# A change to a kernel

A Trainium2 kernel in raw Bass. Each change is traced through the code before it is run; then its result is given, and at the end why.

## The inputs

From the reference program:

~~~python
kernel_name = 'mk_prb_d1_jaxref_r8_866db7'
~~~

The reference program's inputs, by name, type and shape:

~~~text
L0_attn_x: float32 [8, 512, 128]
L0_attn_w_qkv: float32 [128, 3072]
L0_attn_w_out: float32 [1024, 128]
L0_attn_b_out: float32 [128]
L0_attn_logit_scale: float32 [16, 1, 1]
L0_ffn_Wqkv: float32 [6, 128, 3072]
L0_ffn_q_scale: float32 [6, 64]
L0_ffn_k_scale: float32 [6, 64]
L0_ffn_Wo: float32 [6, 1024, 128]
L0_ffn_ln_g: float32 [6, 128]
L0_ffn_ln_b: float32 [6, 128]
L0_ffn_W1: float32 [6, 128, 682]
L0_ffn_b1: float32 [6, 682]
L0_ffn_W2: float32 [6, 341, 128]
L0_ffn_b2: float32 [6, 128]
~~~

## The kernel

This version passes the check below. Parts that the changes do not touch are left out, as marked.

~~~python
from contextlib import ExitStack
import numpy as np
import concourse.bass as bass
from concourse import mybir
P = 128
ALU = mybir.AluOpType
ACT = mybir.ActivationFunctionType
F32 = mybir.dt.float32
I32 = mybir.dt.int32
BF16 = mybir.dt.bfloat16
X = mybir.AxisListType.X
DIM = 128
H, DH = 16, 64
PAIRS = H // 2
INNER = H * DH
WIN = 32
KEYS = 2 * WIN
SEQ = 512
NU = SEQ // P
NW = P // WIN
# ... lines 21 to 24 left out
FH = int(DIM * 4 * 2 / 3)
CH = [P, P, FH - 2 * P]
NC = len(CH)
ONES_ROW = 96
# ... lines 29 to 32 left out
def build(nc, x_in, consts, a_logit, a_bout, a_wqk, a_wv, a_wo, l_wqk, l_wv, l_wo, l_scale, l_w1, l_w2, l_small, out):
    NB = x_in.shape[0]
    L = l_w1.shape[0]
    NBLK = NB * NU
    x_dram = x_in.rearrange("b (k p) d -> p (b k) d", p=P)
    out_dram = out.rearrange("b (k p) d -> b p k d", p=P)
    with ExitStack() as ctx:
        def sb(name, shape, dt=F32):
            return ctx.enter_context(nc.sbuf_tensor(name, shape, dt))
        credits = {}
        def sem(name, credit=0):
            s = ctx.enter_context(nc.semaphore(name))
            credits[name] = (s, credit)
            return s
        def at(name, n):
            return n + credits[name][1]
# ... lines 49 to 51 left out
        xsT = sb("xsT", [P, WIN + SEQ + 1])
        xdup = sb("xdup", [P, NW, 2, KEYS])
        xw = sb("xw", [P, NU, NW, DIM])
        qk = sb("qk", [P, 2 * INNER])
        sq = sb("sq", [P, 2 * INNER])
        t12 = sb("t12", [P, 4 * INNER])
        qn = sb("qn", [P, 2 * INNER])
        qT = sb("qT", [P, PAIRS, P])
        kpad = sb("kpad", [P, H, WIN + SEQ])
        es = sb("es", [P, INNER])
        pn = sb("pn", [P, INNER])
        pT = sb("pT", [P, PAIRS, P])
# ... lines 64 to 67 left out
        mh = sb("mh", [P, H, DIM])
        cst = sb("cst", [P, P + 2 * KEYS])
        tab = sb("tab", [P, 2, NU, 2, DH])
        tabl = sb("tabl", [P, 2, NU, 2, DH])
        qks = sb("qks", [P, 2, DH])
        mask = sb("mask", [P, 2, H // 2, KEYS], BF16)
        identb = sb("identb", [P, P], BF16)
        onesd = sb("onesd", [P, P])
        ss = sb("ss", [P, 2 * H])
        c15 = sb("c15", [P, 2 * H])
        rn = sb("rn", [P, 2 * H])
        rt = sb("rt", [P, 2 * H])
        mx = sb("mx", [P, H])
        den = sb("den", [P, H])
        rden = sb("rden", [P, H])
# ... lines 83 to 99 left out
        w2 = sb("w2", [P, NC, DIM])
# ... lines 101 to 103 left out
        ident = cst[:, 0:P]
        t1 = t12[:, 0:2 * INNER]
        t2 = t12[:, 2 * INNER:4 * INNER]
        kflat = kpad[:].rearrange("p h c -> p (h c)")
        qTA = kflat[:, 0:PAIRS * SEQ].rearrange("p (h c) -> p h c", h=PAIRS)
        kTA = kflat[:, PAIRS * SEQ:2 * PAIRS * SEQ].rearrange("p (h c) -> p h c", h=PAIRS)
        pTA = t12[:].rearrange("p (s k q) -> p s k q", s=2, k=NU)
        eA = es[:].rearrange("p (s k) -> p s k", s=2)
        yA = y[:].rearrange("p h c -> p (h c)")
        xnb = pn[:, 0:SEQ]
        xnn = qT[:].rearrange("p h c -> p (h c)")[:, 0:SEQ]
        qkA, sqA = (qk[:], t1), (sq[:], t2)
        qnA = (qn[:], xw[:].rearrange("p u w d -> p (u w d)"))
        xnT = xsT[:, WIN:WIN + SEQ]
        fin = qk[:, 0:SEQ]
        fT = qk[:, SEQ:2 * SEQ]
        fdg = qk[:, 2 * SEQ:3 * SEQ]
        fd = sq[:, 0:SEQ]
        fsq = sq[:, SEQ:2 * SEQ]
        fxn = sq[:, 2 * SEQ:3 * SEQ]
        fg = t12[:, 0:2 * SEQ].rearrange("p (s c) -> p s c", s=2)
        ps = ctx.enter_context(nc.psum_tensor("ps", [P, 8 * 512], F32))
        def bank(n, w=1):
# ... lines 127 to 132 stand in the diff
        s_wf = sem("s_wf")
        s_wqs = sem("s_wqs")
        s_avg = sem("s_avg")
        s_mask = sem("s_mask")
        s_row = sem("s_row")
# ... lines 138 to 144 left out
        l_gs = sem("l_gs")
        l_rs = sem("l_rs")
# ... lines 147 to 174 left out
        a_ysb = sem("a_ysb")
        a_o = sem("a_o")
        a_b = sem("a_b")
        a_acc = sem("a_acc", 1)
        l_xin = sem("l_xin")
# ... lines 180 to 202 stand in the diff
        l_e = sem("l_e")
        l_den = sem("l_den")
        l_rd = sem("l_rd")
# ... lines 206 to 215 stand in the diff
        f_b = sem("f_b")
        f_bs = sem("f_bs")
        f_in = sem("f_in")
        f_xt = sem("f_xt", 1)
        f_T = sem("f_T")
# ... lines 221 to 229 left out
        f_h = sem("f_h", 2)
        f_o = sem("f_o", 2)
        f_x = sem("f_x", 2)
        s_fin = sem("s_fin")
        s_out = sem("s_out")
# ... lines 235 to 255 stand in the diff
            return ap.rearrange("p (h d) -> p h d", h=n)
        def newton(pool, done, count, root, half, tmp):
            for step in range(RS_POOL):
                to, a, b, op = ((tmp, root, root, ALU.mult), (tmp, tmp, half, ALU.mult),
                                (tmp, c15[:], tmp, ALU.subtract), (root, root, tmp, ALU.mult))[step % 4]
                if step:
                    pool.wait_ge(done, count * RS_POOL + step)
                nc.gpsimd.tensor_tensor(to, a, b, op).then_inc(done, 1)
        def rsqrt(src, dst, tmp, calls, pre, const):
# ... lines 265 to 270 left out
            link(nc.vector.tensor_scalar(src[1], src[0], const, None, pre))
            v = src[1]
            link(nc.vector.tensor_scalar(dst.bitcast(I32), v.bitcast(I32), -0.5, float(0x5F3759DF), ALU.mult, ALU.add))
            for _ in range(3):
                link(nc.vector.scalar_tensor_tensor(out=tmp, in0=dst, scalar=-0.5, in1=dst, op0=ALU.mult, op1=ALU.mult))
                link(nc.vector.tensor_tensor(tmp, tmp, v, ALU.mult))
                link(nc.vector.scalar_tensor_tensor(out=dst, in0=tmp, scalar=1.5, in1=dst, op0=ALU.add, op1=ALU.mult))
        block = ctx.enter_context(nc.Block())
        @block.sync
        def _(sp):
            for s, credit in credits.values():
                if credit:
                    sp.sem_inc(s, credit)
            sp.dma_start(cst[:], consts[:, 0:P + 2 * KEYS]).then_inc(s_ld, 16)
            sp.dma_start(sc[:], a_logit.partition_broadcast(P)).then_inc(s_ld, 16)
            sp.dma_start(boutb[:], a_bout.partition_broadcast(P)).then_inc(s_ld, 16)
            sp.dma_start(tab[:].rearrange("p a b c d -> p (a b c d)"), consts[:, P + 2 * KEYS:]).then_inc(s_ld, 16)
            for b in range(NB):
                sp.dma_start(acc[:, b * SEQ:(b + 1) * SEQ].rearrange("p (k d) -> p k d", k=NU),
                             x_dram[:, b * NU:(b + 1) * NU, :]).then_inc(s_ld, 16)
            def attention_weights(wqk_dram, wv_dram, wo_dram):
                sp.dma_start(wqk[:], wqk_dram).then_inc(s_wa, 16)
                sp.dma_start(wv[:].rearrange("p h d -> p (h d)"), wv_dram).then_inc(s_wa, 16)
                sp.dma_start(wo[:].rearrange("p h d -> p (h d)"), wo_dram).then_inc(s_wa, 16)
# ... lines 295 to 298 left out
            def ffn_weights(l):
                sp.dma_start(w1[:], layer_row(l_w1, l)).then_inc(s_wf, 16)
                sp.dma_start(w2[:].rearrange("p c d -> p (c d)"), layer_row(l_w2, l)).then_inc(s_wf, 16)
                sp.dma_start(sm[:], layer_row(l_small, l)).then_inc(s_wf, 16)
                sp.dma_start(qks[:].rearrange("p a d -> p (a d)"),
                             l_scale[bass.ds(l, 1)].rearrange("a n -> (a n)").partition_broadcast(P)).then_inc(s_wqs, 16)
            attention_weights(a_wqk, a_wv, a_wo)
            ffn_weights(0)
            sp.wait_ge(a_pj, 2 * NBLK)
            sp.wait_ge(s_m, 1)
# ... lines 309 to 315 stand in the diff
            with sp.Fori(0, NB) as b:
                sp.wait_ge(s_fin, b + 1)
                sp.dma_start(out_dram[bass.ds(b, 1)].rearrange("b p k d -> p (b k) d"),
                             x[:, bass.ds(b * SEQ, SEQ)].rearrange("p (k d) -> p k d", k=NU)).then_inc(s_out, 16)
            sp.wait_ge(s_out, 16 * NB)
        @block.gpsimd
        def _(pool):
            nc.gpsimd.memset(onesd[:], 1.0 / DIM).then_inc(s_avg, 1)
            nc.gpsimd.memset(c15[:], 1.5).then_inc(s_avg, 1)
            pool.wait_ge(s_avg, 2)
            with pool.Fori(0, NB) as b:
                pool.wait_ge(a_xn, b + 1)
                nc.gpsimd.tensor_copy(x[:, bass.ds(b * SEQ, SEQ)], xnn).then_inc(a_xcp, 1)
                for u in range(NU):
                    g = b * NU + u
                    pool.wait_ge(a_gs, g + 1)
                    newton(pool, a_rs, g, arn[:, u % 2], ass[:, u % 2], art[:, u % 2])
# ... lines 333 to 359 stand in the diff
        def _(act):
            act.wait_ge(s_ld, 16 * (4 + NB))
            act.activation(identb[:], ident, ACT.Copy).then_inc(s_mask, 1)
            for m in range(2):
                act.activation(mask[:, m], cst[:, P + m * KEYS:P + (m + 1) * KEYS].unsqueeze(1)
                               .to_broadcast([P, H // 2, KEYS]), ACT.Copy).then_inc(s_mask, 1)
# ... lines 366 to 368 left out
            def copy_tokens(b):
                act.wait_ge(a_xt, b + 1)
                act.activation(xnT, ps_x, ACT.Copy).then_inc(a_xtsb, 1)
            def attend(b, more):
                for u in range(NU + 2):
                    if u < NU:
                        g = b * NU + u
                        act.wait_ge(a_qn, at("a_qn", g - 1))
                        for i in range(2):
                            act.wait_ge(a_pj, g * 2 + (i + 1))
                            act.activation(qkA[u % 2][:, i * INNER:(i + 1) * INNER], (pool0, pool1)[i], ACT.Copy).then_inc(a_qk, 1)
                        act.wait_ge(a_qk, at("a_qk", g * 2 + 2))
                        act.activation(sqA[u % 2], qkA[u % 2], ACT.Square).then_inc(a_sq, 1)
                    if u >= 2:
                        g = b * NU + (u - 2)
                        for i in range(2):
                            act.wait_ge(a_t, at("a_t", g * 2 + (i + 1)))
                            act.activation((qTA, kTA)[i][:, :, (u - 2) * P:(u - 1) * P],
                                           (pool2, pool3)[i].rearrange("p (h c) -> p h c", h=PAIRS),
                                           ACT.Copy).then_inc(a_tsb, 1)
                act.wait_ge(a_xn, b + 1)
                act.activation(xnb, xnn, ACT.Copy).then_inc(a_xnb, 1)
                for n in range(TILES + 2 * NU):
# ... lines 392 to 398 left out
                    if 1 <= n <= TILES:
# ... lines 400 to 404 left out
                        act.activation(pTA[:, h % 2, :, qb * P:(qb + 1) * P],
                                       bank(2 + m % 2).rearrange("p (k q) -> p k q", k=NU), ACT.Copy).then_inc(a_ptsb, 1)
                    if n >= 2 * NU and n % NU == 0:
                        h = n // NU - 2
                        act.wait_ge(a_y, b * H + (h + 1))
                        act.activation(yA[:, (h % 2) * SEQ:(h % 2 + 1) * SEQ], bank(4 + h % 2), ACT.Copy).then_inc(a_ysb, 1)
                    if more and n == TILES + 1:
                        copy_tokens(b + 1)
            copy_tokens(0)
            with act.Fori(0, NB - 1) as b:
                attend(b, True)
            attend(NB - 1, False)
# ... lines 417 to 482 stand in the diff
                act.wait_ge(f_xt, at("f_xt", n))
                act.activation(fin, x[:, bass.ds(b * SEQ, SEQ)], ACT.Copy).then_inc(f_in, 1)
            def ffn_copy(n):
                act.wait_ge(f_xt, at("f_xt", n + 1))
                act.activation(fT[0:DH, :], bank(0)[0:DH, :], ACT.Copy)
                act.activation(fT[DH:P, 1:SEQ], bank(0)[DH:P, 0:SEQ - 1], ACT.Copy).then_inc(f_T, 1)
            def ffn_square(n):
                act.wait_ge(f_d, n + 1)
                act.activation(fsq, fd, ACT.Square).then_inc(f_sq, 1)
# ... lines 492 to 494 left out
                act.activation(fg[0:CH[c], c % 2], bank((5, 7, 5)[c])[0:CH[c], :], ACT.Gelu,
                               bias=b1s[0:CH[c], NC + c:NC + c + 1]).then_inc(f_g, 1)
            act.wait_ge(s_zero, 2)
            act.wait_ge(a_xcp, at("a_xcp", NB))
# ... lines 499 to 506 stand in the diff
                act.activation(fT[DH:P, 0:1], xsT[DH:P, 0:1], ACT.Copy)
                ffn_copy(l * NB)
                act.wait_ge(l_x, at("l_x", (l + 1) * NBLK))
                ffn_in(l * NB + 1, 1)
# ... lines 511 to 524 left out
                with act.Fori(0, NB - 3) as b:
# ... lines 526 to 529 left out
        def _(dve):
            def fold(n):
                dve.wait_ge(s_m, n + 1)
                nc.vector.tensor_copy(mh[:].rearrange("p h d -> p (h d)"), bank(2, 4)).then_inc(s_msb, 1)
            dve.wait_ge(s_ld, 16 * (4 + NB))
            nc.vector.tensor_scalar(sc[:], sc[:], MAX_LOG_SCALE, None, ALU.min).then_inc(s_sc, 1)
            nc.vector.memset(fh[DH:P, :, NC - 1], 0.0).then_inc(s_row, 1)
# ... lines 537 to 556 left out
            def normalize_tokens(b):
                tokens = acc[:, bass.ds(b * SEQ, SEQ)]
                dve.wait_ge(a_xcp, at("a_xcp", b))
                nc.vector.tensor_tensor(heads(xnn, NU), heads(tokens, NU),
                                        mv[:, bass.ds(b * NU, NU), 0:1].to_broadcast([P, NU, DIM]), ALU.subtract).then_inc(a_dev, 1)
                dve.wait_ge(a_dev, b + 1)
                nc.vector.tensor_tensor(heads(xnn, NU), heads(xnn, NU),
                                        rstd[:, bass.ds(b * NU, NU)].unsqueeze(2).to_broadcast([P, NU, DIM]),
                                        ALU.mult).then_inc(a_xn, 1)
            def attend(b, more):
                tokens = acc[:, bass.ds(b * SEQ, SEQ)]
                def norms(u):
                    g = b * NU + u
                    half = ass[:, u % 2]
                    dve.wait_ge(a_sq, g + 1)
                    nc.vector.tensor_reduce(half, heads(sqA[u % 2], 2 * H), X, ALU.add).then_inc(a_ss, 1)
                    dve.wait_ge(a_ss, g + 1)
                    nc.vector.tensor_scalar(half, half, NORM_FLOOR, 0.5, ALU.max, ALU.mult).then_inc(a_fl, 1)
                    dve.wait_ge(a_fl, g + 1)
                    nc.vector.tensor_scalar(arn[:, u % 2].bitcast(I32), half.bitcast(I32), -0.5,
                                            float(0x5F3759DF - (1 << 22)), ALU.mult, ALU.add).then_inc(a_gs, 1)
                def normalize(u):
# ... lines 579 to 581 left out
                    nc.vector.tensor_tensor(heads(qnA[v], 2 * H), heads(qkA[v], 2 * H),
                                            arn[:, v].unsqueeze(2).to_broadcast([P, 2 * H, DH]), ALU.mult).then_inc(a_qn, 1)
# ... lines 584 to 588 left out
                for n in range(TILES + 1):
                    if n < TILES:
                        h, i = n // NU, n % 4
                        dve.wait_ge(a_s, b * TILES + (n + 1))
                        nc.vector.tensor_reduce(amx[:, i:i + 1], bank(sbank[n % 3]), X, ALU.max).then_inc(a_mx, 1)
                        dve.wait_ge(a_mx, b * TILES + (n + 1))
                        nc.vector.tensor_scalar(anm[:, i:i + 1], amx[:, i:i + 1], sc[:, h:h + 1], -1.0,
                                                ALU.mult, ALU.mult).then_inc(a_nm, 1)
                    if n >= 1:
                        m, i = n - 1, (n - 1) % 4
                        dve.wait_ge(a_e, b * TILES + (m + 1))
                        nc.vector.reciprocal(ardn[:, i:i + 1], aden[:, i:i + 1]).then_inc(a_rd, 1)
                        dve.wait_ge(a_rd, b * TILES + (m + 1))
                        nc.vector.tensor_scalar(eA[:, m % 2], eA[:, m % 2], ardn[:, i:i + 1], None, ALU.mult).then_inc(a_p, 1)
# ... lines 603 to 605 left out
                nc.vector.tensor_tensor(tokens_b, tokens_b, boutb[:].unsqueeze(1).to_broadcast([P, NU, DIM]),
                                        ALU.add).then_inc(a_b, 1)
                dve.wait_ge(a_b, b + 1)
                dve.wait_ge(a_o, b + 1)
                nc.vector.tensor_tensor(tokens, tokens, ps_out, ALU.add).then_inc(a_acc, 1)
            normalize_tokens(0)
            with dve.Fori(0, NB - 1) as b:
# ... lines 613 to 615 left out
            def scale_tables(l):
                dve.wait_ge(s_wqs, (l + 1) * 16)
                nc.vector.tensor_tensor(tabl[:, 0].rearrange("p b c d -> p b (c d)"), tab[:, 0].rearrange("p b c d -> p b (c d)"),
                                        qks[:].rearrange("p c d -> p (c d)").unsqueeze(1).to_broadcast([P, NU, 2 * DH]),
                                        ALU.mult)
                for lo, hi in ((0, DH // 2), (DH // 2, 0)):
                    t = nc.vector.tensor_tensor(tabl[:, 1, :, :, lo:lo + DH // 2], tab[:, 1, :, :, lo:lo + DH // 2],
                                                qks[:, :, hi:hi + DH // 2].unsqueeze(1).to_broadcast([P, NU, 2, DH // 2]),
# ... lines 624 to 686 stand in the diff
                dve.wait_ge(f_b, l + 1)
                for half in range(2):
                    c0 = half * NC
                    nc.vector.tensor_tensor(b1s[:, c0:c0 + NC - 1], sm[:, 2 + c0:1 + c0 + NC], bank(1)[:, c0:c0 + NC - 1], ALU.add)
                    last = nc.vector.tensor_tensor(b1s[0:CH[-1], c0 + NC - 1:c0 + NC], sm[0:CH[-1], 1 + c0 + NC:2 + c0 + NC],
                                                   bank(1)[0:CH[-1], c0 + NC - 1:c0 + NC], ALU.add)
                last.then_inc(f_bs, 1)
                dve.wait_ge(f_bs, l + 1)
            def ffn_deviation(n):
                dve.wait_ge(f_mu, n + 1)
                dve.wait_ge(f_xn, at("f_xn", n))
                nc.vector.tensor_tensor(fd, fT, bank(1), ALU.subtract).then_inc(f_d, 1)
            def ffn_rstd(n):
                dve.wait_ge(f_var, n + 1)
                rsqrt((bank(2)[:, 0:NU], ss[:, 0:NU]), rn[:, 0:NU], rt[:, 0:NU], n + FIRST, ALU.add, EPS)
                dve.wait_ge(s_rs, (n + (FIRST + 1)) * RS)
                for k in range(NU):
                    dg = nc.vector.tensor_scalar(fdg[:, k * P:(k + 1) * P], ident, rn[:, k:k + 1], float(DIM),
                                                 ALU.mult, ALU.mult)
                dg.then_inc(f_dg, 1)
            def ffn_norm(n):
                dve.wait_ge(f_bc, n + 1)
                dve.wait_ge(f_u, at("f_u", n * NC))
                nc.vector.tensor_tensor(fxn, fd, bank(3), ALU.mult).then_inc(f_xn, 1)
            def ffn_gate(n, parity, c):
# ... lines 712 to 714 left out
                nc.vector.scalar_tensor_tensor(out=fh[0:CH[c], parity, c], in0=bank((4, 6, 4)[c])[0:CH[c], :],
                                               scalar=b1s[0:CH[c], c:c + 1], in1=fg[0:CH[c], c % 2],
                                               op0=ALU.add, op1=ALU.mult).then_inc(f_h, 1)
            def ffn_add(n, b):
                dve.wait_ge(f_o, at("f_o", n + 1))
                xb = x[:, bass.ds(b * SEQ, SEQ)]
                nc.vector.tensor_tensor(xb, xb, bank(6), ALU.add).then_inc(f_x, 1)
# ... lines 722 to 750 left out
            with dve.Fori(0, NB) as b:
                xb = x[:, bass.ds(b * SEQ, SEQ)]
                nc.vector.tensor_tensor(xb, xb, acc[:, bass.ds(b * SEQ, SEQ)], ALU.add).then_inc(s_fin, 1)
        @block.tensor
        def _(pe):
            def fold(n):
                pe.wait_ge(s_wa, (n + 1) * 48)
                for h in range(H):
                    rows = slice(h % 2 * DH, (h % 2 + 1) * DH)
# ... lines 760 to 763 left out
            def project(src, i, pool):
                for s in range(2):
                    m = nc.tensor.matmul(pool[:, s * 512:(s + 1) * 512], src,
                                         wqk[:, i * INNER + s * 512:i * INNER + (s + 1) * 512], start=True, stop=True)
                return m
            def transposes(i, pool, src):
                for a in range(PAIRS):
                    t = nc.tensor.transpose(pool[:, a * P:(a + 1) * P], src[:, i * INNER + a * P:i * INNER + (a + 1) * P], ident)
                return t
# ... lines 773 to 783 left out
            def attend(b, more):
                pe.wait_ge(a_xtsb, b + 1)
                for u in range(NU + 2):
                    if u < NU:
                        g = b * NU + u
                        pe.wait_ge(a_qk, at("a_qk", g * 2))
                        project(xnT[:, u * P:(u + 1) * P], 0, pool0).then_inc(a_pj, 1)
                        project(xnT[:, u * P:(u + 1) * P], 1, pool1).then_inc(a_pj, 1)
                    if u >= 2:
# ... lines 793 to 795 left out
                        transposes(0, pool2, qnA[u % 2]).then_inc(a_t, 1)
                        transposes(1, pool3, qnA[u % 2]).then_inc(a_t, 1)
                pe.wait_ge(a_tsb, at("a_tsb", (b + 1) * (2 * NU)))
                def scores(n):
                    h, qb = n // NU, n % NU
                    rows = slice(h % 2 * DH, (h % 2 + 1) * DH)
# ... lines 802 to 807 left out
                for n in range(TILES + 2 * NU + 1):
                    if n + 2 < TILES:
                        scores(n + 2)
                    if n < TILES:
# ... lines 812 to 814 left out
                        for k in range(NU):
                            t = nc.tensor.transpose(bank(2 + n % 2)[:, k * P:(k + 1) * P], eA[:, n % 2, k * P:(k + 1) * P], ident)
# ... lines 817 to 830 left out
                    if 0 <= h < H:
                        if k == 0:
                            pe.wait_ge(a_ysb, b * H + (h + 1))
                        m = nc.tensor.matmul(ps_out[:, k * DIM:(k + 1) * DIM], yA[:, h % 2 * SEQ + k * P:h % 2 * SEQ + (k + 1) * P],
                                             mh[:, slot(h)], start=(h == 0 and k == 0), stop=(h == H - 1), skip_group_check=True)
                        if h == H - 1 and k == NU - 1:
                            m.then_inc(a_o, 1)
            transpose_tokens(0)
# ... lines 839 to 933 stand in the diff
                for k in range(NU):
                    t = nc.tensor.transpose(bank(0)[:, k * P:(k + 1) * P], fin[:, k * P:(k + 1) * P], ident)
                t.then_inc(f_xt, 1)
            def ffn_mean(n):
# ... lines 938 to 947 left out
            def ffn_up(n, c):
# ... lines 949 to 954 left out
                for half in range(2):
                    m = nc.tensor.matmul(bank((4, 6, 4)[c] + half)[0:CH[c], :],
                                         w1s[:, half * FH + c * P:half * FH + c * P + CH[c]], fxn, start=True, stop=True)
                m.then_inc(f_u, 1)
            def ffn_down(n, parity, done):
                pe.wait_ge(f_h, at("f_h", done))
                for k in range(NU):
                    for c in range(NC):
                        rows = P if c < NC - 1 else ONES_ROW + 1
                        m = nc.tensor.matmul(bank(6)[:, k * DIM:(k + 1) * DIM], fh[0:rows, parity, c, k * P:(k + 1) * P],
                                             w2[0:rows, c], start=(c == 0), stop=(c == NC - 1))
                m.then_inc(f_o, 1)
# ... lines 967 to 975 stand in the diff
                    for c in range(NC):
                        col = half * NC + c
                        m = nc.tensor.matmul(bank(1)[0:CH[c], col:col + 1],
                                             w1[:, half * FH + c * P:half * FH + c * P + CH[c]], sm[:, 1:2], start=True, stop=True)
# ... lines 980 to 1001 left out
                with pe.Fori(0, NB // 2 - 2) as pair:
# ... lines 1003 to 1009 left out
def constants():
# ... lines 1011 to 1015 left out
    half = np.arange(0, DH, 2, dtype=np.float32)
# ... lines 1017 to 1033 left out
def kernel(**inputs):
# ... lines 1035 to 1047 left out
    for half in range(2):
        for c in range(NC):
            lo = half * FH + c * P
# ... lines 1051 to 1074 left out
~~~

## The check

Each version is built for the chip and then run in the instruction-level simulator with its race detector on. The run must end, and the outputs must be finite and agree with the reference within bounds. A version can fail by a data race, a semaphore race, a deadlock, NaN or inf, wrong values, a read of memory that it has not written, or a refusal by the build. The simulator fills memory that was never written with NaN and refuses most reads of bytes that still belong to an earlier tile.

## Change 1, to the kernel above

~~~diff
--- before.py
+++ after.py
@@ -127,6 +127,7 @@
             return ps[:, 512 * n:512 * (n + w)]
         pool0, pool1, pool2, pool3 = bank(0, 2), bank(2, 2), bank(4, 2), bank(6, 2)
         ps_out, ps_x = bank(6), bank(7)
+        ps_o = ps[:, 0:DIM]
         sbank = (0, 1, 7)
         s_ld = sem("s_ld")
         s_wa = sem("s_wa")
@@ -180,23 +181,22 @@
         l_xt = sem("l_xt", 2)
         l_xsT = sem("l_xsT")
         l_xdup = sem("l_xdup")
-        l_xw = sem("l_xw")
+        l_xw = sem("l_xw", 1)
         l_xwsb = sem("l_xwsb", 1)
         l_pq = sem("l_pq")
-        l_pk = sem("l_pk")
-        l_q = sem("l_q")
-        l_k = sem("l_k")
+        l_pk = sem("l_pk", 3)
         l_sqq = sem("l_sqq", 1)
-        l_sq = sem("l_sq", 1)
+        l_sqk = sem("l_sqk", 1)
         l_ss = sem("l_ss", 1)
-        l_rp = sem("l_rp", 2)
-        l_rot = sem("l_rot")
+        l_rq = sem("l_rq", 1)
+        l_rk = sem("l_rk", 1)
+        l_rotq = sem("l_rotq", 1)
+        l_rotk = sem("l_rotk", 1)
         l_qn = sem("l_qn", 1)
         l_tq = sem("l_tq")
         l_tk = sem("l_tk", 1)
         l_qT = sem("l_qT")
         l_kT = sem("l_kT")
-        l_kT2 = sem("l_kT2")
         l_s = sem("l_s", 1)
         l_mx = sem("l_mx")
         l_sub = sem("l_sub", 2)
@@ -206,10 +206,9 @@
         l_p = sem("l_p", 1)
         l_pt = sem("l_pt", 1)
         l_pT = sem("l_pT")
-        l_y0 = sem("l_y0")
-        l_y1 = sem("l_y1")
-        l_y0sb = sem("l_y0sb", 1)
-        l_y1sb = sem("l_y1sb", 3)
+        l_y = sem("l_y", 4)
+        l_y0sb = sem("l_y0sb", 2)
+        l_y1sb = sem("l_y1sb", 2)
         l_o = sem("l_o", 1)
         l_x = sem("l_x", 1)
         f_w = sem("f_w")
@@ -235,21 +234,23 @@
         def keys(odd, u):
             rows = slice(odd * DH, (odd + 1) * DH)
             return (kpad[rows].rearrange("p (a s) c -> p a s c", s=2)[:, :, odd, WIN + u * P:WIN + (u + 1) * P],
-                    pool1[rows].rearrange("p (h c) -> p h c", h=PAIRS))
+                    pool2[rows].rearrange("p (h c) -> p h c", h=PAIRS))
+        DEPTH = 5
         def layer_blocks(eng, l, turn, after_first=None):
             g0 = l * NBLK
-            for c in (-3, -2, -1):
-                turn(g0, 0, c, False)
-                if c == -3 and after_first:
+            for c in range(-DEPTH, 0):
+                turn(g0, 0, c, NBLK)
+                if c == -DEPTH and after_first:
                     after_first()
-            if NB > 1:
-                with eng.Fori(0, NB - 1) as b:
-                    for c in range(NU):
-                        turn(g0 + b * NU, b * NU, c, False)
-            for c in range(NU):
-                turn(g0 + (NB - 1) * NU, (NB - 1) * NU, c, True)
-        def stages(c, last):
-            return [c + k >= 0 and (not last or c + k < NU) for k in range(4)]
+            whole = NB - 2
+            with eng.Fori(0, whole) as b:
+                for c in range(NU):
+                    turn(g0 + b * NU, b * NU, c, NBLK)
+            for b in range(whole, NB):
+                for c in range(NU):
+                    turn(g0 + b * NU, b * NU, c, (NB - b) * NU)
+        def stages(c, left):
+            return [0 <= c + k < left for k in range(DEPTH + 1)]
         def slot(h):
             return h % 2 * PAIRS + h // 2
         def heads(ap, n):
@@ -309,7 +310,7 @@
             layer_attention_weights(0)
             if L > 1:
                 with sp.Fori(1, L) as l:
-                    sp.wait_ge(l_pk, l * NBLK)
+                    sp.wait_ge(l_pk, at("l_pk", l * NBLK))
                     layer_attention_weights(l)
                     sp.wait_ge(f_x, at("f_x", l * NB))
                     ffn_weights(l)
@@ -333,27 +334,25 @@
             pool.wait_ge(a_acc, at("a_acc", NB))
             nc.gpsimd.memset(xsT[:], 0.0).then_inc(s_zero, 1)
             nc.gpsimd.memset(kpad[:], 0.0).then_inc(s_zero, 1)
-            def turn(g, lb, c, last):
-                has = stages(c, last)
-                if has[2]:
-                    n = c + 2
-                    pool.wait_ge(l_q, g + (n + 1))
-                    pool.wait_ge(l_ss, at("l_ss", g + n))
-                    nc.gpsimd.tensor_tensor(sq[:, 0:INNER], qk[:, 0:INNER], qk[:, 0:INNER], ALU.mult).then_inc(l_sqq, 1)
-                    for i in range(2):
-                        half = slice(i * INNER, (i + 1) * INNER)
-                        pool.wait_ge(l_rp, at("l_rp", (g + n) * 2 + (i + 1)))
-                        rotated = nc.gpsimd.tensor_tensor(t1[:, half], t1[:, half], t2[:, half], ALU.add)
-                    rotated.then_inc(l_rot, 1)
-                    pool.wait_ge(l_rot, g + (n + 1))
-                    pool.wait_ge(l_gs, g + (n + 1))
-                    newton(pool, l_rs, g + n, rn[:], ss[:], rt[:])
+            def turn(g, lb, c, left):
+                has = stages(c, left)
+                if has[3]:
+                    n = c + 3
+                    pool.wait_ge(l_rq, at("l_rq", g + (n + 1)))
+                    nc.gpsimd.tensor_tensor(t1[:, 0:INNER], t1[:, 0:INNER], t2[:, 0:INNER], ALU.add).then_inc(l_rotq, 1)
                 if has[1]:
                     n = c + 1
                     pool.wait_ge(l_rd, g + (n + 1))
                     pool.wait_ge(l_pt, at("l_pt", g + n))
                     nc.gpsimd.tensor_tensor(heads(pn[:], H), heads(es[:], H),
                                             rden[:].unsqueeze(2).to_broadcast([P, H, KEYS]), ALU.mult).then_inc(l_p, 1)
+                if has[3]:
+                    n = c + 3
+                    pool.wait_ge(l_rk, at("l_rk", g + (n + 1)))
+                    nc.gpsimd.tensor_tensor(t1[:, INNER:2 * INNER], t1[:, INNER:2 * INNER], t2[:, INNER:2 * INNER],
+                                            ALU.add).then_inc(l_rotk, 1)
+                    pool.wait_ge(l_gs, g + (n + 1))
+                    newton(pool, l_rs, g + n, rn[:], ss[:], rt[:])
             with pool.Fori(0, L) as l:
                 layer_blocks(pool, l, turn)
         @block.scalar
@@ -417,66 +416,64 @@
             def windows(u):
                 a = xsT[:, u * P:u * P + KEYS]
                 return bass.AP(a.tensor, a.offset, [list(a.ap[0]), [WIN, NW], [1, KEYS]])
-            def copy_y(count, odd, done_y, copied, src):
-                act.wait_ge(done_y, count)
-                act.activation(y[:].rearrange("p (a s) (w q) -> p s w a q", s=2, w=NW)[:, odd],
-                               src.rearrange("p (w a q) -> p w a q", w=NW, a=PAIRS), ACT.Copy).then_inc(copied, 1)
-            def turn(g, lb, c, last):
-                has = stages(c, last)
+            def copy_y(odd, src):
+                return act.activation(y[:].rearrange("p (a s) (w q) -> p s w a q", s=2, w=NW)[:, odd],
+                                      src.rearrange("p (w a q) -> p w a q", w=NW, a=PAIRS), ACT.Copy)
+            def turn(g, lb, c, left):
+                has = stages(c, left)
                 if has[3]:
                     n = c + 3
+                    act.wait_ge(l_pk, at("l_pk", g + (n + 1)))
+                    act.wait_ge(l_ss, at("l_ss", g + n))
+                    act.activation(sq[:, INNER:2 * INNER], pool1, ACT.Square).then_inc(l_sqk, 1)
+                if has[2]:
+                    n = c + 2
+                    act.wait_ge(l_tq, g + (n + 1))
+                    act.wait_ge(l_s, at("l_s", g + n))
+                    act.activation(qT[:].rearrange("p h c -> p (h c)"), pool0, ACT.Copy).then_inc(l_qT, 1)
+                    act.wait_ge(l_tk, at("l_tk", g + (n + 1)))
+                    act.activation(*keys(0, n % NU), ACT.Copy)
+                    act.activation(*keys(1, n % NU), ACT.Copy).then_inc(l_kT, 1)
+                if has[5]:
+                    n = c + 5
                     act.wait_ge(l_xt, at("l_xt", g + (n - 1)))
                     act.activation(xin[:, n % 2], x[:, bass.ds((lb + n) * DIM, DIM)], ACT.Copy).then_inc(l_xin, 1)
-                if has[2]:
-                    n = c + 2
-                    act.wait_ge(l_rp, at("l_rp", (g + n) * 2))
-                    act.wait_ge(l_sqq, at("l_sqq", g + n))
-                    act.wait_ge(l_sq, at("l_sq", g + n))
-                    act.wait_ge(l_pq, g + (n + 1))
-                    act.activation(qk[:, 0:INNER], pool0, ACT.Copy).then_inc(l_q, 1)
-                if has[2]:
-                    n = c + 2
-                    act.wait_ge(l_pk, g + (n + 1))
-                    act.activation(qk[:, INNER:2 * INNER], pool1, ACT.Copy).then_inc(l_k, 1)
                 if has[1]:
                     n = c + 1
-                    act.wait_ge(l_tq, g + (n + 1))
-                    act.activation(qT[:].rearrange("p h c -> p (h c)"), pool0, ACT.Copy).then_inc(l_qT, 1)
-                if has[1]:
-                    n = c + 1
-                    u = n % NU
-                    act.wait_ge(l_tk, at("l_tk", g + (n + 1)))
-                    act.activation(*keys(0, u), ACT.Copy).then_inc(l_kT, 1)
-                if has[0]:
-                    n = c
                     act.wait_ge(l_pt, at("l_pt", g + (n + 1)))
+                    act.wait_ge(l_y, at("l_y", g + n))
                     act.activation(pT[:].rearrange("p h c -> p (h c)"), pool2, ACT.Copy).then_inc(l_pT, 1)
-                if has[2]:
-                    n = c + 2
-                    act.wait_ge(l_xw, g + (n + 1))
+                if has[4]:
+                    n = c + 4
+                    act.wait_ge(l_xw, at("l_xw", g + (n + 1)))
+                    act.wait_ge(l_y, at("l_y", g + (n - 3)))
                     act.activation(xw[:, n % NU].rearrange("p w d -> p (w d)"), ps_x, ACT.Copy).then_inc(l_xwsb, 1)
-                if has[2]:
-                    n = c + 2
-                    act.wait_ge(l_k, g + (n + 1))
-                    act.wait_ge(l_ss, at("l_ss", g + n))
-                    act.activation(sq[:, INNER:2 * INNER], qk[:, INNER:2 * INNER], ACT.Square).then_inc(l_sq, 1)
-                if has[0]:
-                    copy_y(g + (c + 1), 0, l_y0, l_y0sb, pool2)
-                if has[3]:
-                    n = c + 3
+                if has[5]:
+                    n = c + 5
                     u = n % NU
                     act.wait_ge(l_xt, at("l_xt", g + (n + 1)))
+                    act.wait_ge(l_pk, at("l_pk", g + (n - 2)))
                     act.activation(xsT[0:DH, WIN + u * P:WIN + (u + 1) * P], ps_x[0:DH, 0:P], ACT.Copy)
                     act.activation(xsT[DH:P, WIN + 1 + u * P:WIN + 1 + (u + 1) * P], ps_x[DH:P, 0:P],
                                    ACT.Copy).then_inc(l_xsT, 1)
                     act.wait_ge(l_xsT, g + (n + 1))
+                    act.wait_ge(l_xw, at("l_xw", g + n))
                     for twice in range(2):
                         dup = act.activation(xdup[:, :, twice, :], windows(u), ACT.Copy)
                     dup.then_inc(l_xdup, 1)
-                if has[0]:
-                    copy_y(g + (c + 1), 1, l_y1, l_y1sb, pool1)
                 if has[1]:
                     n = c + 1
+                    act.wait_ge(l_y, at("l_y", g + (n + 1)))
+                    act.wait_ge(l_o, at("l_o", g + n))
+                    copy_y(0, pool2).then_inc(l_y0sb, 1)
+                    copy_y(1, pool0).then_inc(l_y1sb, 1)
+                if has[4]:
+                    n = c + 4
+                    act.wait_ge(l_pq, g + (n + 1))
+                    act.wait_ge(l_ss, at("l_ss", g + n))
+                    act.activation(sq[:, 0:INNER], pool3, ACT.Square).then_inc(l_sqq, 1)
+                if has[2]:
+                    n = c + 2
                     act.wait_ge(l_sub, at("l_sub", g + (n + 1)))
                     act.activation(es[:], es[:], ACT.Exp, scale=QK_SCALE).then_inc(l_e, 1)
             def ffn_in(n, b):
@@ -499,8 +496,6 @@
             with act.Fori(0, L) as l:
                 act.wait_ge(f_x, at("f_x", l * NB))
                 layer_blocks(act, l, turn)
-                act.wait_ge(l_rp, at("l_rp", (l + 1) * NBLK * 2))
-                act.wait_ge(l_sqq, at("l_sqq", (l + 1) * NBLK))
                 act.wait_ge(l_x, at("l_x", l * NBLK + NU))
                 ffn_in(l * NB, 0)
                 act.wait_ge(f_xt, at("f_xt", l * NB + 1))
@@ -624,63 +619,63 @@
                                                 ALU.mult)
                 t.then_inc(s_tab, 1)
                 dve.wait_ge(s_tab, l + 1)
-            def turn(g, lb, c, last):
-                has = stages(c, last)
-                def odd_keys(n):
-                    dve.wait_ge(l_tk, at("l_tk", g + (n + 1)))
-                    nc.vector.tensor_copy(*keys(1, n % NU)).then_inc(l_kT2, 1)
-                if has[1] and not has[2]:
-                    odd_keys(c + 1)
-                if has[2]:
-                    n = c + 2
-                    u = n % NU
-                    for i, copied in enumerate((l_q, l_k)):
-                        if i == 1 and has[1]:
-                            odd_keys(c + 1)
-                        half = slice(i * INNER, (i + 1) * INNER)
-                        q3, t13, t23 = (heads(a[:, half], H) for a in (qk, t1, t2))
-                        dve.wait_ge(copied, g + (n + 1))
-                        if i == 0:
-                            dve.wait_ge(l_qn, at("l_qn", g + n))
-                        nc.vector.tensor_tensor(t13, q3, tabl[:, 0, u, i].unsqueeze(1).to_broadcast([P, H, DH]), ALU.mult)
-                        for lo, hi in ((0, DH // 2), (DH // 2, 0)):
-                            sine = nc.vector.tensor_tensor(
-                                t23[:, :, lo:lo + DH // 2], q3[:, :, hi:hi + DH // 2],
-                                tabl[:, 1, u, i, lo:lo + DH // 2].unsqueeze(1).to_broadcast([P, H, DH // 2]), ALU.mult)
-                        sine.then_inc(l_rp, 1)
-                    dve.wait_ge(l_sqq, at("l_sqq", g + (n + 1)))
-                    dve.wait_ge(l_sq, at("l_sq", g + (n + 1)))
+            def rotate(i, n, src, done):
+                u = n % NU
+                half = slice(i * INNER, (i + 1) * INNER)
+                q3, t13, t23 = heads(src, H), heads(t1[:, half], H), heads(t2[:, half], H)
+                nc.vector.tensor_tensor(t13, q3, tabl[:, 0, u, i].unsqueeze(1).to_broadcast([P, H, DH]), ALU.mult)
+                for lo, hi in ((0, DH // 2), (DH // 2, 0)):
+                    sine = nc.vector.tensor_tensor(
+                        t23[:, :, lo:lo + DH // 2], q3[:, :, hi:hi + DH // 2],
+                        tabl[:, 1, u, i, lo:lo + DH // 2].unsqueeze(1).to_broadcast([P, H, DH // 2]), ALU.mult)
+                sine.then_inc(done, 1)
+            def turn(g, lb, c, left):
+                has = stages(c, left)
+                if has[1]:
+                    n = c + 1
+                    dve.wait_ge(l_e, g + (n + 1))
+                    nc.vector.tensor_reduce(den[:], heads(es[:], H), X, ALU.add).then_inc(l_den, 1)
+                    dve.wait_ge(l_den, g + (n + 1))
+                    nc.vector.reciprocal(rden[:], den[:]).then_inc(l_rd, 1)
+                if has[3]:
+                    n = c + 3
+                    dve.wait_ge(l_sqk, at("l_sqk", g + (n + 1)))
+                    dve.wait_ge(l_qn, at("l_qn", g + n))
+                    dve.wait_ge(l_rotk, at("l_rotk", g + n))
+                    rotate(1, n, pool1, l_rk)
                     nc.vector.tensor_reduce(ss[:], heads(sq[:], 2 * H), X, ALU.add).then_inc(l_ss, 1)
                     dve.wait_ge(l_ss, at("l_ss", g + (n + 1)))
                     nc.vector.tensor_scalar(ss[:], ss[:], NORM_FLOOR, 0.5, ALU.max, ALU.mult).then_inc(l_fl, 1)
                     dve.wait_ge(l_fl, g + (n + 1))
                     nc.vector.tensor_scalar(rn[:].bitcast(I32), ss[:].bitcast(I32), -0.5, float(0x5F3759DF - (1 << 22)),
                                             ALU.mult, ALU.add).then_inc(l_gs, 1)
-                if has[1]:
-                    n = c + 1
-                    dve.wait_ge(l_s, at("l_s", g + (n + 1)))
-                    nc.vector.tensor_reduce(mx[:], heads(pool0, H), X, ALU.max).then_inc(l_mx, 1)
-                    dve.wait_ge(l_mx, g + (n + 1))
-                    dve.wait_ge(l_p, at("l_p", g + n))
-                    nc.vector.tensor_tensor(heads(es[:], H), heads(pool0, H),
-                                            mx[:].unsqueeze(2).to_broadcast([P, H, KEYS]), ALU.subtract).then_inc(l_sub, 1)
-                if has[1]:
-                    n = c + 1
-                    dve.wait_ge(l_e, g + (n + 1))
-                    nc.vector.tensor_reduce(den[:], heads(es[:], H), X, ALU.add).then_inc(l_den, 1)
-                    dve.wait_ge(l_den, g + (n + 1))
-                    nc.vector.reciprocal(rden[:], den[:]).then_inc(l_rd, 1)
                 if has[0]:
                     n = c
                     dve.wait_ge(l_o, at("l_o", g + (n + 1)))
                     xb = x[:, bass.ds((lb + n) * DIM, DIM)]
-                    nc.vector.tensor_tensor(xb, xb, ps_out[:, 0:DIM], ALU.add).then_inc(l_x, 1)
+                    nc.vector.tensor_tensor(xb, xb, ps_o, ALU.add).then_inc(l_x, 1)
                 if has[2]:
                     n = c + 2
+                    dve.wait_ge(l_s, at("l_s", g + (n + 1)))
+                    nc.vector.tensor_reduce(mx[:], heads(pool1, H), X, ALU.max).then_inc(l_mx, 1)
+                    dve.wait_ge(l_mx, g + (n + 1))
+                    dve.wait_ge(l_p, at("l_p", g + n))
+                    nc.vector.tensor_tensor(heads(es[:], H), heads(pool1, H),
+                                            mx[:].unsqueeze(2).to_broadcast([P, H, KEYS]), ALU.subtract).then_inc(l_sub, 1)
+                if has[3]:
+                    n = c + 3
                     dve.wait_ge(l_rs, (g + (n + 1)) * RS_POOL)
+                    dve.wait_ge(l_rotq, at("l_rotq", g + (n + 1)))
+                    dve.wait_ge(l_rotk, at("l_rotk", g + (n + 1)))
                     dve.wait_ge(l_tk, at("l_tk", g + n))
                     nc.vector.tensor_tensor(heads(qn[:], 2 * H), heads(t1, 2 * H),
                                             rn[:].unsqueeze(2).to_broadcast([P, 2 * H, DH]), ALU.mult).then_inc(l_qn, 1)
+                if has[4]:
+                    n = c + 4
+                    dve.wait_ge(l_sqq, at("l_sqq", g + (n + 1)))
+                    dve.wait_ge(l_qn, at("l_qn", g + n))
+                    dve.wait_ge(l_rotq, at("l_rotq", g + n))
+                    rotate(0, n, pool3, l_rq)
             def ffn_bias(l):
                 dve.wait_ge(s_wf, (l + 1) * 48)
                 nc.vector.tensor_scalar(w1s[:], w1[:], sm[:, 0:1], None, ALU.mult).then_inc(f_w, 1)
@@ -839,95 +834,96 @@
             with pe.Fori(0, NB - 1) as b:
                 attend(b, True)
             attend(NB - 1, False)
-            def turn(g, lb, c, last):
-                has = stages(c, last)
+            def turn(g, lb, c, left):
+                has = stages(c, left)
+                if has[2]:
+                    n = c + 2
+                    pe.wait_ge(l_qn, at("l_qn", g + (n + 1)))
+                    pe.wait_ge(l_y1sb, at("l_y1sb", g + (n - 1)))
+                    transposes(0, pool0, qn[:]).then_inc(l_tq, 1)
+                    pe.wait_ge(l_y0sb, at("l_y0sb", g + (n - 1)))
+                    transposes(1, pool2, qn[:]).then_inc(l_tk, 1)
+                if has[0]:
+                    n = c
+                    pe.wait_ge(l_y0sb, at("l_y0sb", g + (n + 1)))
+                    pe.wait_ge(l_y1sb, at("l_y1sb", g + (n + 1)))
+                    if has[2]:
+                        pe.wait_ge(l_qT, g + (n + 3))
+                    for odd in range(2):
+                        for h in range(odd, H, 2):
+                            m = nc.tensor.matmul(ps_o, y[:, h], mh[:, slot(h)], start=(h == 0), stop=(h == H - 1))
+                    m.then_inc(l_o, 1)
+                if has[1]:
+                    n = c + 1
+                    pe.wait_ge(l_p, at("l_p", g + (n + 1)))
+                    if has[2]:
+                        pe.wait_ge(l_kT, g + (n + 2))
+                    else:
+                        pe.wait_ge(l_y0sb, at("l_y0sb", g + n))
+                    for a in range(PAIRS):
+                        t = nc.tensor.transpose(pool2[:, a * P:(a + 1) * P], pn[:, a * P:(a + 1) * P], ident)
+                    t.then_inc(l_pt, 1)
+                if has[4]:
+                    n = c + 4
+                    pe.wait_ge(l_xdup, g + (n + 1))
+                    pe.wait_ge(l_rq, at("l_rq", g + n))
+                    pe.wait_ge(l_sqq, at("l_sqq", g + n))
+                    for w in range(NW):
+                        t = nc.tensor.transpose(ps_x[:, w * DIM:(w + 1) * DIM], xdup[:, w].rearrange("p a k -> p (a k)"), ident)
+                    t.then_inc(l_xw, 1)
                 if has[2]:
                     n = c + 2
                     u = n % NU
-                    block_T = xsT[:, WIN + u * P:WIN + (u + 1) * P]
-                    pe.wait_ge(l_xsT, g + (n + 1))
-                    pe.wait_ge(l_sub, at("l_sub", g + (n - 1)))
-                    project(block_T, 0, pool0).then_inc(l_pq, 1)
-                    pe.wait_ge(l_y1sb, at("l_y1sb", g + (n - 2)))
-                    project(block_T, 1, pool1).then_inc(l_pk, 1)
-                if has[1]:
-                    n = c + 1
-                    pe.wait_ge(l_qn, at("l_qn", g + (n + 1)))
-                    if has[2]:
-                        pe.wait_ge(l_q, g + (n + 2))
+                    if has[3]:
+                        pe.wait_ge(l_rk, at("l_rk", g + (n + 2)))
+                        pe.wait_ge(l_sqk, at("l_sqk", g + (n + 2)))
                     else:
                         pe.wait_ge(l_sub, at("l_sub", g + n))
-                    transposes(0, pool0, qn[:]).then_inc(l_tq, 1)
-                if has[1]:
-                    n = c + 1
-                    if has[2]:
-                        pe.wait_ge(l_k, g + (n + 2))
-                    else:
-                        pe.wait_ge(l_y1sb, at("l_y1sb", g + (n - 1)))
-                    transposes(1, pool1, qn[:]).then_inc(l_tk, 1)
-                if has[0]:
-                    n = c
-                    pe.wait_ge(l_p, at("l_p", g + (n + 1)))
-                    pe.wait_ge(l_y0sb, at("l_y0sb", g + n))
-                    for a in range(PAIRS):
-                        t = nc.tensor.transpose(pool2[:, a * P:(a + 1) * P], pn[:, a * P:(a + 1) * P], ident)
-                    t.then_inc(l_pt, 1)
-                if has[2]:
-                    n = c + 2
-                    pe.wait_ge(l_xdup, g + (n + 1))
-                    for w in range(NW):
-                        t = nc.tensor.transpose(ps_x[:, w * DIM:(w + 1) * DIM], xdup[:, w].rearrange("p a k -> p (a k)"), ident)
-                    t.then_inc(l_xw, 1)
-                if has[1]:
-                    n = c + 1
-                    u = n % NU
                     pe.wait_ge(l_qT, g + (n + 1))
                     pe.wait_ge(l_kT, g + (n + 1))
-                    pe.wait_ge(l_kT2, g + (n + 1))
                     for s in range(2):
-                        nc.tensor.matmul(pool0[:, s * 512:(s + 1) * 512], identb[:],
+                        nc.tensor.matmul(pool1[:, s * 512:(s + 1) * 512], identb[:],
                                          mask[:, 0 if u == 0 else 1].rearrange("p h k -> p (h k)"), start=True, stop=False,
                                          skip_group_check=True)
                     for a in range(PAIRS):
                         for w in range(NW):
                             key0 = u * P + w * WIN
-                            m = nc.tensor.matmul(pool0[w * WIN:(w + 1) * WIN, a * 2 * KEYS:(a + 1) * 2 * KEYS],
+                            m = nc.tensor.matmul(pool1[w * WIN:(w + 1) * WIN, a * 2 * KEYS:(a + 1) * 2 * KEYS],
                                                  qT[:, a, w * WIN:(w + 1) * WIN], kpad[:, 2 * a:2 * a + 2, key0:key0 + KEYS],
                                                  start=False, stop=True, skip_group_check=True)
                     m.then_inc(l_s, 1)
-                if has[0]:
-                    n = c
-                    pe.wait_ge(l_pT, g + (n + 1))
-                    pe.wait_ge(l_xwsb, at("l_xwsb", g + (n + 1)))
-                    windows_times(0, n, pool2).then_inc(l_y0, 1)
-                if has[3]:
-                    n = c + 3
+                if has[5]:
+                    n = c + 5
                     pe.wait_ge(l_xin, g + (n + 1))
                     pe.wait_ge(l_xwsb, at("l_xwsb", g + n))
                     nc.tensor.transpose(ps_x[:, 0:P], xin[:, n % 2], ident).then_inc(l_xt, 1)
-                if has[0]:
-                    n = c
-                    if has[1]:
-                        pe.wait_ge(l_kT, g + (n + 2))
-                        pe.wait_ge(l_kT2, g + (n + 2))
+                if has[1]:
+                    n = c + 1
+                    pe.wait_ge(l_pT, g + (n + 1))
+                    pe.wait_ge(l_xwsb, at("l_xwsb", g + (n + 1)))
+                    pe.wait_ge(l_x, at("l_x", g + n))
+                    windows_times(n, (pool2, pool0)).then_inc(l_y, 1)
+                if has[4]:
+                    n = c + 4
+                    u = n % NU
+                    block_T = xsT[:, WIN + u * P:WIN + (u + 1) * P]
+                    pe.wait_ge(l_xsT, g + (n + 1))
+                    pe.wait_ge(l_xwsb, at("l_xwsb", g + (n + 1)))
+                    if has[5]:
+                        pe.wait_ge(l_xsT, g + (n + 2))
+                    project(block_T, 0, pool3).then_inc(l_pq, 1)
+                    if has[2]:
+                        pe.wait_ge(l_sub, at("l_sub", g + (n - 1)))
                     else:
-                        pe.wait_ge(l_y1sb, at("l_y1sb", g + n))
-                    windows_times(1, n, pool1).then_inc(l_y1, 1)
-                if has[0]:
-                    n = c
-                    pe.wait_ge(l_y0sb, at("l_y0sb", g + (n + 1)))
-                    pe.wait_ge(l_x, at("l_x", g + n))
+                        pe.wait_ge(l_rk, at("l_rk", g + n))
+                        pe.wait_ge(l_sqk, at("l_sqk", g + n))
+                    project(block_T, 1, pool1).then_inc(l_pk, 1)
+            def windows_times(n, pools):
+                for w in range(NW):
                     for odd in range(2):
-                        if odd:
-                            pe.wait_ge(l_y1sb, at("l_y1sb", g + (n + 1)))
-                        for h in range(odd, H, 2):
-                            m = nc.tensor.matmul(ps_out[:, 0:DIM], y[:, h], mh[:, slot(h)], start=(h == 0), stop=(h == H - 1))
-                    m.then_inc(l_o, 1)
-            def windows_times(odd, n, pool):
-                rows = slice(odd * KEYS, (odd + 1) * KEYS)
-                for w in range(NW):
-                    m = nc.tensor.matmul(pool[:, w * PAIRS * WIN:(w + 1) * PAIRS * WIN], xw[rows, n % NU, w],
-                                         pT[rows, :, w * WIN:(w + 1) * WIN], start=True, stop=True)
+                        rows = slice(odd * KEYS, (odd + 1) * KEYS)
+                        m = nc.tensor.matmul(pools[odd][:, w * PAIRS * WIN:(w + 1) * PAIRS * WIN], xw[rows, n % NU, w],
+                                             pT[rows, :, w * WIN:(w + 1) * WIN], start=True, stop=True)
                 return m
             def ffn_transpose(n):
                 pe.wait_ge(f_in, n + 1)
@@ -967,9 +963,8 @@
             with pe.Fori(0, L) as l:
                 fold(l + 1)
                 layer_blocks(pe, l, turn, after_first=lambda: pe.wait_ge(s_msb, l + 2))
-                pe.wait_ge(l_sub, at("l_sub", (l + 1) * NBLK))
+                pe.wait_ge(l_x, at("l_x", (l + 1) * NBLK))
                 ffn_transpose(l * NB)
-                pe.wait_ge(l_x, at("l_x", (l + 1) * NBLK))
                 pe.wait_ge(s_wf, (l + 1) * 48)
                 pe.wait_ge(f_w, l + 1)
                 for half in range(2):
~~~

### Trace

1. Diff, in order.
 - New view `ps_o = ps[:, 0:DIM]` (bank 0).
 - Semaphores: `l_q`, `l_k`, `l_sq`, `l_rp`, `l_rot`, `l_kT2`, `l_y0` and `l_y1` go. `l_sqk`, `l_rq`, `l_rk`, `l_rotq`, `l_rotk` and `l_y` arrive. Credits of `l_xw`, `l_pk`, `l_y0sb` and `l_y1sb` change.
 - `keys` reads pool2. DEPTH is 5; `stages` takes `left`; the last two batches are unrolled.
 - SP: the `l_pk` wait goes through `at`.
 - GpSimd: squares go; q and k rotations split.
 - ACT: squares from PSUM, both key copies, one y copy step.
 - DVE: rotates from pool1 and pool3; scores in pool1.
 - PE: q and k projections to pool3 and pool1, transposes to pool0 and pool2, y to pool2 and pool0, output in bank 0.
 - ACT's two waits before `ffn_in` go; PE waits `l_x` before `ffn_transpose`.

2. Stages. Prologue c=-5..-1 has left NBLK; c=-5 gives only has[5], n=0; c=-4 gives n=1 for k=5 and n=0 for k=4. In the loop b≤NB-3, so real remaining is at least 12 and the largest c+5 is 8. Batch NB-2 has left 8: c=3 gives c+5=8, refused. The last has left 4: c=3 keeps only has[0]. Each block meets each stage once, and `n % NU` is right because g is a multiple of 4.

3. Credits. Is any first wait unmet? `l_pk` at n-2=-2 asks 1 of 3; `l_y` at -3 asks 1 of 4; `l_y1sb` and `l_y0sb` at -1 ask 1 of 2; `l_xw`, `l_rq`, `l_rotq`, `l_rotk`, `l_sqq` and `l_sqk` at 0 ask 1 of 1. SP adds credits before its DMAs. Could a PE increment stand in for the credit on `l_pk`? PE's first projection waits `l_xsT`, which ACT raises only after its own `l_pk` wait of 1, met by SP. Closed.

4. Bank 0 and pool0, middle turn c. PE: q transposes of c+2, then ps_o of c, then y1 of c+1. Transposes wait `l_y1sb` at c+1, so y of c is copied. Is ps_o of c-1 still being read? In turn c-1 the y step had n=c and waited `l_x` at g+c, so it was added. ps_o of c waits `l_qT, g + (n + 3)`, so the qT copy of c+2 is finished. y1 waits `l_x` at c+1, the add of c. At c=-1 has[0] is absent, so that `l_qT` wait is missing; the pn transposes wait `l_kT` 2, and ACT issues kT after qT, while the scores wait `l_qT` itself. In the tail without has[2], ps_o follows `l_y1sb`. No overlap remains.

5. Pool2. k transposes of c+2 wait `l_y0sb` at c+1; pn transposes of c+1 wait `l_kT` c+3; y0 waits `l_pT` c+2. ACT increments `l_kT` on the second key copy, behind the first in its FIFO. In the tail the pn transposes wait `l_y0sb` c+1. Good.

6. Pool1. k projection of c+3 came in turn c-1. ACT squares it after `l_pk`; DVE waits `l_sqk` before `rotate(1, ...)`, so the two readers never share the bank at once, which the Trainium skill's PSUM page calls a collision even between reads. Scores of c+2 wait `l_rk` and `l_sqk` c+4. Projection of c+4 waits `l_sub` g+c+3, the subtraction of c+2. At c=-4 and -3 the else branch waits `l_rk` and `l_sqk` at n. The fold's banks 2-5 are guarded by `s_msb` after the c=-5 turn, which touches bank 7 only. With has[3] absent, scores wait `l_sub` c+2, the previous block. Each writer has its guard.

7. Pool3 and ps_x share bank 7. Window transposes of c+4 wait `l_rq` and `l_sqq` g+c+4, so q of c+3 has been read by both engines. The xin transpose of c+5 waits `l_xwsb` covering c+4. Then q projection of c+4 waits `l_xsT` c+6, the copies of c+5. In the tail, where has[5] fails, `l_xwsb` n+1 covers it. DVE rotates q only after `l_sqq`. Covered.

8. Do row tiles collide in `windows_times`? odd=0 uses rows 0-63 into pool2 (banks 4-5), odd=1 rows 64-127 into pool0 (banks 0-1); never one bank. The single `l_y` rides the last matmul; the skill's TensorE page states matmuls start and complete in program order. `start=True` clears bits of w=0's columns at w=1, but neither accumulates further.

9. SBUF reuse.
 - `xsT`: block n overwrites block n-4 and, by the shifted half, the first column of the slot of n-3; `l_pk` at n-2 proves n-3 projected.
 - `xw` slot of n-4: `l_y` at n-3 proves it read.
 - `xdup` waits `l_xw` n; `pT` waits `l_y` n; `qT` and `kpad` wait `l_s` n; `y` waits `l_o` n.
 - `sq`: both squares wait `l_ss` n. The reduction reads the q half too: DVE had waited `l_sqq` for that block one turn before, in rotate 0.
 - `t1`,`t2`: rotations wait `l_qn` n and their own `l_rotq` or `l_rotk` n; qn waits both rotations n+1.
 - `ss`,`rn`,`rt`: next reduction follows qn of n-1, which waited all of `l_rs`; `l_gs` then holds Newton.
 - `qn` waits `l_tk`; `es` waits `l_p`; `pn` waits `l_pt`; `rden` follows `l_e`, behind `l_p`.

10. Is there a circular wait? Assume turn c-1 is complete. DVE's rden needs exp of c+1 from c-1; GpSimd does rotq of c+3, then pn. ACT squares k, and copies qT and kT after PE's opening transposes. PE then does ps_o, pt and xw transposes, whose xdup came in c-1. DVE's rotate k releases the scores; the xin transpose needs ACT's xw copy, which needs only pt and the xw transposes. DVE adds x after `l_o`, before scores are reduced. y follows pT and `l_x`. PE's q projection needs ACT's xsT copy, which precedes copy_y. ACT then copies y, squares q after `l_ss`, and awaits sub; DVE's sub needs scores and pn. PE's k projection needs that sub. DVE's last rotate needs the q square, available. No cycle.

11. Layer ends. Removed ACT waits guarded `qk`; the printed layer turns no longer write or read `qk`, so `fin` and `fT` need none there. PE's `l_x` for all blocks covers bank 0 before `ffn_transpose`, and the final y copies, subtractions and rotations lie behind it. A new layer's first xin waits all `f_x`. SP reloads `wqk` after every k projection; q was issued earlier on PE.

12. Legality. GpSimd now touches only SBUF. Each DVE operation has at most one PSUM tensor input. ACT squares fp32 PSUM into SBUF. The lines left out may still name removed semaphores; nothing printed does.

13. Forecast: no fault follows from the printed lines. The riskiest access is the y1 write to bank 0 over ps_o, closed by `pe.wait_ge(l_x, at("l_x", g + n))`; the next is bank 7 shared by ps_x and pool3, closed by `l_xsT, g + (n + 2)`. A pass is expected.

Verdict before the run: it passes the check (chance of passing: 88 in 100).

### Result

The version passed the check. It also gave the right result on a Trainium2 chip.

## Why change 1 passed

A near version failed with a data race:

~~~text
PsumBankConflict: PSUM bank conflict (core 0): DVE READ(ps) and the earlier Activation READ(ps) both use PSUM bank 6, partitions 0-31, and nothing orders them: the earlier instruction is Activation instruction #1344 and engine DVE is only synchronized with Activation instructions through #1341.
Prior Instruction I-2239 : ACT Activation wait:S[l_ss]>=R[Activation_tmp_2206] out=[dt.float32@sq_set:[[2048, 128], [1, 1024]]] in=[dt.float32@ps_set+3072:[[4096, 128], [1, 1024]], 0, 1, 0] func=ActivationFunctionType.Square  update:S[l_sqq]++1
[cut]
~~~

From that version to this one:

~~~diff
--- before.py
+++ after.py
@@ -468,8 +468,4 @@
                     copy_y(0, pool2).then_inc(l_y0sb, 1)
                     copy_y(1, pool0).then_inc(l_y1sb, 1)
-                if has[2]:
-                    n = c + 2
-                    act.wait_ge(l_sub, at("l_sub", g + (n + 1)))
-                    act.activation(es[:], es[:], ACT.Exp, scale=QK_SCALE).then_inc(l_e, 1)
                 if has[4]:
                     n = c + 4
@@ -477,4 +473,8 @@
                     act.wait_ge(l_ss, at("l_ss", g + n))
                     act.activation(sq[:, 0:INNER], pool3, ACT.Square).then_inc(l_sqq, 1)
+                if has[2]:
+                    n = c + 2
+                    act.wait_ge(l_sub, at("l_sub", g + (n + 1)))
+                    act.activation(es[:], es[:], ACT.Exp, scale=QK_SCALE).then_inc(l_e, 1)
             def ffn_in(n, b):
                 act.wait_ge(f_xt, at("f_xt", n))
@@ -640,10 +640,8 @@
                 if has[3]:
                     n = c + 3
-                    dve.wait_ge(l_pk, at("l_pk", g + (n + 1)))
+                    dve.wait_ge(l_sqk, at("l_sqk", g + (n + 1)))
                     dve.wait_ge(l_qn, at("l_qn", g + n))
                     dve.wait_ge(l_rotk, at("l_rotk", g + n))
                     rotate(1, n, pool1, l_rk)
-                    dve.wait_ge(l_sqq, at("l_sqq", g + (n + 1)))
-                    dve.wait_ge(l_sqk, at("l_sqk", g + (n + 1)))
                     nc.vector.tensor_reduce(ss[:], heads(sq[:], 2 * H), X, ALU.add).then_inc(l_ss, 1)
                     dve.wait_ge(l_ss, at("l_ss", g + (n + 1)))
@@ -675,5 +673,5 @@
                 if has[4]:
                     n = c + 4
-                    dve.wait_ge(l_pq, g + (n + 1))
+                    dve.wait_ge(l_sqq, at("l_sqq", g + (n + 1)))
                     dve.wait_ge(l_qn, at("l_qn", g + n))
                     dve.wait_ge(l_rotq, at("l_rotq", g + n))
~~~

The easiest break is two engines reading one projection. ACT squares q out of `pool3` (banks 6-7) and k out of `pool1` (banks 2-3), while DVE rotates the same banks. Reads alone collide: the Trainium skill's PSUM page says VectorE and ScalarE reads of one bank and quadrant raise PSUM_COLLISION and mostly return wrong data. The message applies the same rule.

In the near version DVE waited `l_pq, g + (n + 1)`, which PE's projection raises, so nothing ordered DVE's rotation behind ACT's square. The message names the square that updates `l_sqq`, reading at offset 3072, which is bank 6. The DVE instruction is cut off, but `rotate(0, n, pool3, l_rq)` is the only DVE read of bank 6 in the printed `turn`.

This version waits `dve.wait_ge(l_sqq, at("l_sqq", g + (n + 1)))` first; the credit of 1 makes that the square of this same block. PE refills bank 7 only after `l_rq` and `l_sqq`.

Bank pair 2-3 had the same gap, since DVE waited `l_pk` there and met `l_sqk` only after rotating. `l_sqk` now comes before `rotate(1, n, pool1, l_rk)`. The message shown does not report a collision on those banks. The reduction needs no further `l_sqq` wait, because the q rotation one turn earlier already made it.

The trace in hindsight. The forecast was right. Steps 6 and 7 decided it: they put DVE's rotations behind `l_sqk` and `l_sqq`, and step 6 named the read-against-read collision that the near version hit in bank 6. Step 13 ranked the y1 write over `ps_o` as riskiest; the near run shows a failure at the bank 6 reads, which step 7 had closed in one sentence. The pass settles for the simulator the bank sharing and the circular-wait question of step 10, and the chip result was right too. Step 12 left open whether omitted lines still name removed semaphores; the build and run settle that.

To carry over. When a change lets ACT and DVE both read a matmul result straight from PSUM, check that one reader waits on the other's semaphore and not only on the matmul's, since two reads of one bank and quadrant also collide.
